# A change to a kernel

A Trainium2 kernel in raw Bass. Each change is traced through the code before it is run; then its result is given, and at the end why.

## The inputs

From the reference program:

~~~python
kernel_name = 'mk_macaron_d2_jaxref_r8_e247c4'
~~~

The reference program's inputs, by name, type and shape:

~~~text
L0_attn_x: float32 [4, 1024, 128]
L0_attn_router_w: float32 [128, 4]
L0_attn_in_w: float32 [4, 128, 772]
L0_attn_conv_w: float32 [4, 512, 4]
L0_attn_conv_b: float32 [4, 512]
L0_attn_dt_bias: float32 [4, 4]
L0_attn_A_log: float32 [4, 4]
L0_attn_D_skip: float32 [4, 4]
L0_attn_norm_w: float32 [4, 256]
L0_attn_out_w: float32 [4, 256, 128]
L0_ffn_w1s: float32 [128, 512]
L0_ffn_w2s: float32 [128, 512]
L0_ffn_w3s: float32 [512, 128]
L0_ffn_W1: float32 [8, 128, 512]
L0_ffn_W2: float32 [8, 128, 512]
L0_ffn_W3: float32 [8, 512, 128]
L0_ffn_Wg: float32 [128, 8]
L1_attn_w_q: float32 [16, 128]
L1_attn_b_q: float32 [16]
L1_attn_w_k: float32 [16, 128]
L1_attn_b_k: float32 [16]
L1_ffn_W1: float32 [8, 128, 512]
L1_ffn_b1: float32 [8, 512]
L1_ffn_W2: float32 [8, 512, 128]
L1_ffn_b2: float32 [8, 128]
L1_ffn_Wg: float32 [128, 8]
L1_ffn_bg: float32 [8]
~~~

## The kernel

This version passes the check below. Parts that the changes do not touch are left out, as marked.

~~~python
import numpy as np
import concourse.bass as bass
from concourse import mybir
from contextlib import ExitStack
F32 = mybir.dt.float32
BF16 = mybir.dt.bfloat16
I32 = mybir.dt.int32
U32 = mybir.dt.uint32
ALU = mybir.AluOpType
# ... lines 10 to 16 stand in the diff
TOK = BATCH * SEQ
NT = TOK // P
GRP = 4
NG = NT // GRP
NE = 8
FF = 512
FB = FF // P
# ... lines 24 to 27 left out
MEH = ME * MH
NM = ME + MEH
TAPS = 4
# ... lines 31 to 34 left out
        self.sem = ctx.enter_context(nc.semaphore(name))
        self.unit = unit
        self.base = self.lead = lead * unit
    def at(self, n):
        return n * self.unit + self.base
    def close(self, total):
        self.base += total * self.unit
class Bench:
# ... lines 43 to 47 left out
    def scope(self, stack):
        self.stages += 1
        tag = self.stages
        return lambda name, shape, dt=F32: stack.enter_context(self.nc.sbuf_tensor(f"{name}_{tag}", shape, dt))
    def counter(self, name, unit=1, lead=LEAD):
        if name not in self.counters:
            self.counters[name] = Signal(self.nc, self.ctx, name, unit, lead)
            self.new.append(self.counters[name])
        return self.counters[name]
    def settle(self, eng):
        eng.sem_inc(self.counters["settled"].sem, 1)
    def start(self):
        if self.new:
            with self.nc.Block() as block:
                @block.sync
                def _(sp):
                    for s in self.new:
                        if s.lead:
                            sp.sem_inc(s.sem, s.lead)
            self.new = []
def bcast(ap, axis, n):
    shape = list(ap.shape)
    return ap.unsqueeze(axis).to_broadcast(shape[:axis] + [n] + shape[axis:])
# ... lines 71 to 96 left out
def prepare(k, router, nr, loads, keep_rows):
    with ExitStack() as stack:
        back = k.scope(stack)("back", [P, NG, k.pending, GRP, D]) if k.pending else None
        normalised(k, back, router, nr, loads, keep_rows)
def normalised(k, back, router, nr, loads, keep_rows):
# ... lines 102 to 105 left out
    var_ready, rstd_ready, xn_ready = (k.counter(n) for n in ("prep_var_ready", "prep_rstd_ready", "prep_xn_ready"))
    own, pool_own = k.counter("prep_vector_step"), k.counter("prep_pool_step")
    transposed, xt_copied, routed, logits_kept = (
        k.counter(n) for n in ("prep_transposed", "prep_xt_copied", "prep_routed", "prep_logits_kept"))
    stored = k.counter("prep_stored", 16)
    returned = back_counters(k)
    xnT, stat, mv, rstd = k.xnT, k.stat, k.mv, k.rstd
# ... lines 113 to 115 left out
    with nc.Block() as block:
        @block.vector
        def _(dve):
            V = nc.vector
            def statistics(g):
# ... lines 121 to 128 left out
                ins.then_inc(var_ready.sem, 1)
            def normalise(g):
                r = g % 2
                dve.wait_ge(rstd_ready.sem, rstd_ready.at(g + 1))
# ... lines 133 to 136 left out
                ins.then_inc(xn_ready.sem, 1)
# ... lines 138 to 143 left out
        def _(pool):
            for g in range(NG):
                r = g % 2
                pool.wait_ge(var_ready.sem, var_ready.at(g + 1))
                pool.wait_ge(xn_ready.sem, xn_ready.at(g - 1))
                nc.gpsimd.tensor_tensor(rstd[:, r, :], mv[:, r, :, 1], k.eps[:, 0:GRP], ALU.add).then_inc(pool_own.sem, 1)
                pool.wait_ge(pool_own.sem, pool_own.at(g + 1))
                nc.gpsimd.tensor_tensor(rstd[:, r, :], rstd[:, r, :], k.minus_half[:, 0:GRP],
                                        ALU.pow).then_inc(rstd_ready.sem, 1)
        @block.sync
        def _(sp):
            bring_back(k, sp, top, back, returned)
            for dst, src in loads:
                sp.dma_start(dst, src, allow_slow_non_contiguous=True).then_inc(weights_in.sem, 16)
            if keep_rows:
                for g in range(NG):
                    sp.wait_ge(xn_ready.sem, xn_ready.at(g + 1))
                    sp.dma_start(rows[:, g * GRP:(g + 1) * GRP, :], xn[:, g * GRP:(g + 1) * GRP, :]).then_inc(stored.sem, 16)
                sp.wait_ge(stored.sem, stored.at(NG))
            sp.wait_ge(weights_in.sem, weights_in.at(len(loads)))
        @block.tensor
        def _(pe):
            def transpose(g):
                r = g % 2
                pe.wait_ge(xn_ready.sem, xn_ready.at(g + 1))
                pe.wait_ge(xt_copied.sem, xt_copied.at(g - 1))
                for j in range(GRP):
                    ins = nc.tensor.transpose(ps_t[:, r, j * P:(j + 1) * P], xn[:, g * GRP + j, :], k.ident[:, :])
                ins.then_inc(transposed.sem, 1)
            def score(g):
                r = g % 2
                pe.wait_ge(xt_copied.sem, xt_copied.at(g + 1))
                pe.wait_ge(logits_kept.sem, logits_kept.at(g - 1))
                for j in range(GRP):
                    ins = nc.tensor.matmul(ps_r[:, r, j * nr:(j + 1) * nr], xnT[:, (g * GRP + j) * P:(g * GRP + j + 1) * P],
                                           router, start=True, stop=True)
                ins.then_inc(routed.sem, 1)
            for g in range(NG + 1):
                if g < NG:
                    transpose(g)
                if g and nr:
                    score(g - 1)
        @block.scalar
        def _(act):
            def copy(g):
                act.wait_ge(transposed.sem, transposed.at(g + 1))
                nc.scalar.copy(xnT[:, g * GRP * P:(g + 1) * GRP * P], ps_t[:, g % 2, :]).then_inc(xt_copied.sem, 1)
            def keep(g):
                act.wait_ge(routed.sem, routed.at(g + 1))
                nc.scalar.copy(k.logits[:, g * GRP * nr:(g + 1) * GRP * nr], ps_r[:, g % 2, 0:GRP * nr]
                               ).then_inc(logits_kept.sem, 1)
            for g in range(NG + 1):
                if g < NG:
                    copy(g)
                if g and nr:
                    keep(g - 1)
# ... lines 200 to 209 left out
    k.first_added, k.added = k.counter("back_first_added"), k.counter("back_added")
    return [k.counter(f"back_returned{g}", 16) for g in range(NG)]
def bring_back(k, sp, top, back, returned):
# ... lines 213 to 215 left out
    for g in range(NG):
        for c in range(top):
            sp.dma_start(back[:, g, c], kept[:, c, g * GRP:(g + 1) * GRP, :]).then_inc(returned[g].sem, 16)
def take_back(k, dve, g, top, back, returned):
    if not top:
        return
    V = k.nc.vector
    dve.wait_ge(returned[g].sem, returned[g].at(top))
    if top == 1:
        xg = k.x[:, g * GRP * D:(g + 1) * GRP * D]
        V.scalar_tensor_tensor(xg, back[:, g, 0].rearrange("p j d -> p (j d)"), 0.5, xg,
                               ALU.mult, ALU.add).then_inc(k.added.sem, 1)
        dve.wait_ge(k.added.sem, k.added.at(g + 1))
# ... lines 229 to 237 left out
    ins.then_inc(k.added.sem, 1)
    dve.wait_ge(k.added.sem, k.added.at(g + 1))
# ... lines 240 to 247 left out
    V, eq, sel = k.nc.vector, k.by_expert[4], k.by_expert[c]
# ... lines 249 to 254 left out
    V, cnt, incl = k.nc.vector, k.rt[2], k.rt[3]
# ... lines 256 to 260 left out
    V = k.nc.vector
# ... lines 262 to 270 left out
    V, r4 = k.nc.vector, k.by_expert[4]
# ... lines 272 to 281 left out
    V = k.nc.vector
# ... lines 283 to 290 left out
def route(k, slots):
# ... lines 292 to 300 left out
    V = nc.vector
# ... lines 302 to 327 left out
        def _(act):
            act.wait_ge(weights.sem, weights.at(1))
            nc.scalar.activation(k.small[:, 0:NT], k.small[:, 0:NT], ACT.Exp).then_inc(expd.sem, 1)
            for n in range(NB):
                match_lanes(k, act, n, slots, top)
        @block.gpsimd
        def _(pool):
            for n in range(NB):
                match_tiles(k, pool, n, slots)
        @block.tensor
        def _(pe):
            pe.wait_ge(marks.sem, marks.at(1))
            nc.tensor.matmul(ps_rank, k.before[:, :], k.marks[:, :], start=True, stop=True)
            nc.tensor.matmul(ps_cnt, k.ones_bf[:, :], k.marks[:, :], start=True, stop=True).then_inc(counted.sem, 1)
            open_table(k, slots)
            for n in range(NB):
                place_tensor(k, pe, n, slots)
# ... lines 345 to 356 left out
    V, r = k.nc.vector, n % 2
# ... lines 358 to 365 left out
def match_lanes(k, act, n, slots, top):
# ... lines 367 to 369 left out
    k.nc.scalar.activation(k.oh_slot[:, r, :, 0:slots], k.match[:, r, :, 0:slots], ACT.Copy,
                           scale=k.lane[:, top - 1:top]).then_inc(k.lanes_put.sem, 1)
# ... lines 372 to 379 left out
    V, table, own = k.nc.vector, k.ps[:, 6, 0:2 * slots], k.place_own
# ... lines 381 to 404 left out
        ins = k.nc.tensor.matmul(k.ps[:, 6, 0:2 * slots], k.oh_lane[:, n % 2, j, :], k.oh_slot[:, n % 2, j, 0:2 * slots],
                                 start=False, stop=False, skip_group_check=True)
    ins.then_inc(k.placed.sem, 1)
def shared(k, shared_loads, expert_loads, slots, early):
    nc = k.nc
    place_counters(k)
    NU = NG * FB
    shared_in, expert_in = k.counter("shared_weights_in", 16), k.counter("expert_weights_in", 16)
    var_ready, rstd_ready, xn_ready = (k.counter(n) for n in ("prep_var_ready", "prep_rstd_ready", "prep_xn_ready"))
    own, pool_own = k.counter("prep_vector_step"), k.counter("prep_pool_step")
    transposed, xt_copied, routed, logits_kept = (
        k.counter(n) for n in ("prep_transposed", "prep_xt_copied", "prep_routed", "prep_logits_kept"))
    stored = k.counter("prep_stored", 16)
    route_own, marks, counted = (k.counter(f"route_{n}") for n in ("vector_step", "marks_ready", "counted"))
    up, acted, ready, down_done, added = (k.counter(f"shared_{n}") for n in ("up", "acted", "inner_ready", "down", "added"))
    gathered = [k.counter(f"slot_gathered{r}", 16, lead=0) for r in range(early)]
    w12, w3 = k.w12[:, NE, :], k.w3[:, NE]
    h1, h2, py = k.ps[:, 0:2, :], k.ps[:, 2:4, :], k.ps[:, 4:6, :]
# ... lines 423 to 425 left out
    stat, mv, rstd, x, xn, xnT = k.stat, k.mv, k.rstd, k.x, k.xn, k.xnT
    rows = k.xn_rows.rearrange("(p t) d -> p t d", t=NT)
    TURN = {0: 1, 1: 2, 2: 3, 3: 4, 4: 5, 6: 6, 8: 7}
# ... lines 429 to 432 left out
    with nc.Block() as block:
        @block.vector
        def _(dve):
# ... lines 436 to 446 left out
            def normalise(g):
# ... lines 448 to 453 left out
                ins.then_inc(xn_ready.sem, 1)
# ... lines 455 to 461 left out
            def add(g):
                dve.wait_ge(down_done.sem, down_done.at(g + 1))
                xg = x[:, g * GRP * D:(g + 1) * GRP * D]
                V.scalar_tensor_tensor(xg, py[:, g % 2, :], 0.5, xg, ALU.mult, ALU.add).then_inc(added.sem, 1)
# ... lines 466 to 502 left out
            dve.wait_ge(added.sem, added.at(NG))
            k.route_steps = do.n
        @block.gpsimd
        def _(pool):
            for g in range(NG):
                r = g % 2
                pool.wait_ge(var_ready.sem, var_ready.at(g + 1))
                pool.wait_ge(xn_ready.sem, xn_ready.at(g - 1))
                nc.gpsimd.tensor_tensor(rstd[:, r, :], mv[:, r, :, 1], k.eps[:, 0:GRP], ALU.add).then_inc(pool_own.sem, 1)
                pool.wait_ge(pool_own.sem, pool_own.at(g + 1))
                nc.gpsimd.tensor_tensor(rstd[:, r, :], rstd[:, r, :], k.minus_half[:, 0:GRP],
                                        ALU.pow).then_inc(rstd_ready.sem, 1)
            for n in range(NG):
                match_tiles(k, pool, n, slots)
            pool.wait_ge(stored.sem, stored.at(NG))
            pool.wait_ge(k.place_own.sem, k.place_own.at(5))
            for s in range(early):
                nc.gpsimd.indirect_dma_start(k.rows_in[:, s, :], None, k.xn_rows[:, :],
                                             bass.IndirectOffsetOnAxis(ap=k.slot_token[:, s:s + 1], axis=0)
                                             ).then_inc(gathered[s].sem, 16)
        @block.sync
        def _(sp):
            for dst, src in shared_loads:
                sp.dma_start(dst, src, allow_slow_non_contiguous=True).then_inc(shared_in.sem, 16)
            for dst, src in expert_loads:
                sp.dma_start(dst, src, allow_slow_non_contiguous=True).then_inc(expert_in.sem, 16)
            for g in range(NG):
                sp.wait_ge(xn_ready.sem, xn_ready.at(g + 1))
                sp.dma_start(rows[:, g * GRP:(g + 1) * GRP, :], xn[:, g * GRP:(g + 1) * GRP, :]).then_inc(stored.sem, 16)
            sp.wait_ge(stored.sem, stored.at(NG))
            sp.wait_ge(expert_in.sem, expert_in.at(len(expert_loads)))
        @block.tensor
        def _(pe):
            def turn(g):
                pe.wait_ge(xn_ready.sem, xn_ready.at(g + 1))
                pe.wait_ge(xt_copied.sem, xt_copied.at(g))
# ... lines 539 to 541 left out
            def score(g):
                pe.wait_ge(xt_copied.sem, xt_copied.at(g + 1))
# ... lines 544 to 548 left out
            def up_block(u):
# ... lines 550 to 552 left out
                if b == 0:
                    pe.wait_ge(xt_copied.sem, xt_copied.at(g + 1))
# ... lines 555 to 559 left out
            def down_group(g):
                r = g % 2
                pe.wait_ge(ready.sem, ready.at((g + 1) * FB))
                pe.wait_ge(added.sem, added.at(g - 1))
# ... lines 564 to 586 left out
        def _(act):
            def copy(g):
                act.wait_ge(transposed.sem, transposed.at(g + 1))
                nc.scalar.copy(xnT[:, g * GRP * P:(g + 1) * GRP * P], ps_t).then_inc(xt_copied.sem, 1)
            def keep(g):
                act.wait_ge(routed.sem, routed.at(g + 1))
                nc.scalar.copy(k.logits[:, g * GRP * NE:(g + 1) * GRP * NE], ps_s).then_inc(logits_kept.sem, 1)
            nc.scalar.activation(k.spare[:, 1:2], k.zero[:, 0:1], ACT.Gelu)
            copy(0)
            for u in range(NU):
                act.wait_ge(up.sem, up.at(u + 1))
                act.wait_ge(ready.sem, ready.at(u - 1))
                nc.scalar.activation(k.gl[:, u % 2, :], h1[:, u % 2, :], ACT.Gelu).then_inc(acted.sem, 1)
                if u in TURN:
                    copy(TURN[u])
                if u in SCORE:
                    keep(SCORE[u])
                if 17 <= u < 25:
                    match_lanes(k, act, u - 17, slots, 1)
# ... lines 606 to 617 left out
def experts(k, top, slots, early=0, by_token=False):
# ... lines 619 to 626 left out
    ps_t, py = k.ps[:, 0:2, 0:P], k.ps[:, 6:8, 0:D]
# ... lines 628 to 642 left out
    with nc.Block() as block:
        @block.gpsimd
        def _(pool):
            def gather(s):
                q = s % AHEAD
                if s >= AHEAD:
                    pool.wait_ge(transposed.sem, transposed.at(s - AHEAD + 1))
                nc.gpsimd.indirect_dma_start(k.rows_in[:, q, :], None, k.xn_rows[:, :],
                                             bass.IndirectOffsetOnAxis(ap=k.slot_token[:, s:s + 1], axis=0)
                                             ).then_inc(gathered[q].sem, 16)
            def scatter(s):
                pool.wait_ge(y_ready.sem, y_ready.at(s + 1))
                nc.gpsimd.indirect_dma_start(kept, bass.IndirectOffsetOnAxis(ap=k.slot_row[:, s:s + 1], axis=0),
                                             k.y[:, s % RING, :], None).then_inc(stored[s % RING].sem, 16)
            for t in range(slots + LEADS):
                if early <= t < slots:
                    gather(t)
                if t >= LEADS and not by_token:
                    scatter(t - LEADS)
            for q in range(RING):
                pool.wait_ge(stored[q].sem, stored[q].at((slots - q + RING - 1) // RING))
        @block.sync
        def _(sp):
            if by_token:
                for s in range(slots):
                    sp.wait_ge(y_ready.sem, y_ready.at(s + 1))
                    sp.dma_start(kept[s * P:(s + 1) * P, :], k.y[:, s % RING, :]).then_inc(stored[s % RING].sem, 16)
        @block.tensor
        def _(pe):
            def turn(s, q, n):
                pe.wait_ge(gathered[q].sem, gathered[q].at(n + 1))
                pe.wait_ge(gT_ready.sem, gT_ready.at(s - 1))
                nc.tensor.transpose(ps_t[:, q % 2, :], k.rows_in[:, q, :], k.ident[:, :]).then_inc(transposed.sem, 1)
# ... lines 676 to 708 left out
        def _(act):
            def weights(s, q, n, e):
                act.wait_ge(up_done.sem, up_done.at(s - 1))
                nc.scalar.copy(k.w_slot[:, q % 2, :], w_up[:, ds(e * wide, wide)]).then_inc(weights_ready.sem, 1)
            def rows(s, q, n):
                act.wait_ge(transposed.sem, transposed.at(s + 1))
                act.wait_ge(up_done.sem, up_done.at(s - 1))
                nc.scalar.copy(k.gT[:, q % 2, :], ps_t[:, q % 2, :]).then_inc(gT_ready.sem, 1)
# ... lines 717 to 720 left out
            def gelu_or_tanh(s, q, n, e):
                act.wait_ge(biased.sem, biased.at(s + 1))
                act.wait_ge(down_done.sem, down_done.at(s - 3))
                with act.If(e % 2 == 0):
                    nc.scalar.activation(k.inner_slot[:, q, :], k.hb[:, q, :], ACT.Gelu).then_inc(act_done.sem, 1)
                with act.Else():
                    nc.scalar.activation(k.inner_slot[:, q, :], k.hb[:, q, :], ACT.Tanh, scale=0.5).then_inc(act_done.sem, 1)
# ... lines 728 to 739 left out
        def _(dve):
            V = nc.vector
            def weights(s, q, n, e):
                dve.wait_ge(up_done.sem, up_done.at(s - 1))
                V.tensor_copy(k.w_slot[:, q % 2, 0:wide], w_up[:, ds(e * wide, wide)]).then_inc(weights_ready.sem, 1)
# ... lines 745 to 749 left out
            def bias(s, q, n, e):
                dve.wait_ge(up_done.sem, up_done.at(s + 1))
                V.tensor_tensor(k.hb[:, q, :].rearrange("p (b t) -> p b t", b=FB),
                                h1[:, q, :].rearrange("p (b t) -> p b t", b=FB),
                                bcast(k.b1[:, ds(e * FB, FB)], 2, P), ALU.add).then_inc(biased.sem, 1)
# ... lines 755 to 773 left out
            def step(at, expert):
# ... lines 775 to 781 left out
                else:
                    if at(1):
                        bias(*at(1), expert(1))
# ... lines 785 to 793 left out
        biased.close(slots)
    for q in range(AHEAD):
        gathered[q].close((slots - q + AHEAD - 1) // AHEAD)
# ... lines 797 to 807 stand in the diff
    w_turned, w_ready = k.counter("attn_w_turned"), k.counter("attn_w_ready")
    masks, zeros = k.counter("attn_masks"), k.counter("attn_zeros")
    projected, qk_ready = k.counter("attn_projected"), k.counter("attn_qk_ready")
    scored, summed, maxed, expd, turned, pt_ready, mixed, added = (
        k.counter(f"attn_{n}") for n in ("scored", "sum_inverted", "max_ready", "exp_done", "probs_turned",
                                        "probsT_ready", "mixed", "added"))
    own = k.counter("attn_vector_step")
    weights_in, bias_in = k.counter("weights_in", 16), k.counter("attn_bias_in", 16)
    stat_own, pool_own = k.counter("prep_vector_step"), k.counter("prep_pool_step")
# ... lines 817 to 828 stand in the diff
        keep, fill = S("keep", [P, P]), S("fill", [P, P])
        top, nmax, total, inv = S("top", [P, 2]), S("nmax", [P, 2]), S("total", [P, 8]), S("inv", [P, 2])
        shift = S("shift", [P, 2, GRP])
        x, xn, xnT, stat, mv, rstd = k.x, k.xn, k.xnT, k.stat, k.mv, k.rstd
        loads = [(wqk[:, 0, :], w["L1_attn_w_q"]), (wqk[:, 1, :], w["L1_attn_w_k"])]
        biases = [(bqk[0:QK, 0:1], w["L1_attn_b_q"].unsqueeze(1)), (bqk[0:QK, 1:2], w["L1_attn_b_k"].unsqueeze(1))]
        ps_s = [k.ps[:, 2 * r:2 * r + 2, :].rearrange("p b n -> p (b n)") for r in range(2)]
        ps_t = k.ps[:, 4:6, :].rearrange("p b n -> p (b n)")
        ps_o, ps_p = k.ps[:, 6, 0:D], k.ps[:, 7, :]
        def block_of(n):
            b, i = divmod(n, QB)
            q = (LAST if b == BATCH - 1 else ORDER)[i]
            return b, q, b * QB + q
# ... lines 842 to 847 stand in the diff
            if n > 0:
                eng.wait_ge(signal.sem, signal.at(n))
        k.start()
        with nc.Block() as block:
            @block.sync
# ... lines 853 to 858 stand in the diff
                def deviations(g):
                    r = g % 2
                    wait(pool, var_ready, g + 1)
                    wait(pool, xn_ready, g - 1)
                    G.tensor_tensor(rstd[:, r, :], mv[:, r, :, 1], k.eps[:, 0:GRP], ALU.add).then_inc(pool_own.sem, 1)
                    wait(pool, pool_own, g * 3 + 1)
                    G.tensor_tensor(rstd[:, r, :], rstd[:, r, :], k.minus_half[:, 0:GRP], ALU.pow).then_inc(pool_own.sem, 1)
                    wait(pool, pool_own, g * 3 + 2)
                    G.tensor_tensor(shift[:, r, :], rstd[:, r, :], mv[:, r, :, 0], ALU.mult).then_inc(pool_own.sem, 1)
                    wait(pool, pool_own, g * 3 + 3)
                    G.tensor_scalar(shift[:, r, :], shift[:, r, :], -1.0, None, ALU.mult).then_inc(rstd_ready.sem, 1)
                def fetch(g, c):
                    for t in range(g * GRP, (g + 1) * GRP):
                        G.indirect_dma_start(back[:, g, c, t % GRP, :], None, k.y_rows[0:SLOTS2 * P, :],
                                             bass.IndirectOffsetOnAxis(ap=k.pos[:, c * NT + t:c * NT + t + 1], axis=0)
                                             ).then_inc(returned[g].sem, 16)
                G.memset(bqk[:, :], 0.0).then_inc(masks.sem, 1)
                fetch(0, 0)
                fetch(0, 1)
                G.affine_select(out=keep[:, :], in_=k.ones[:, :], compare_op=ALU.is_ge, fill=0.0, base=0,
                                pattern=[[-1, P]], channel_multiplier=1).then_inc(masks.sem, 1)
                wait(pool, masks, 2)
                G.tensor_scalar(fill[:, :], keep[:, :], -1.0, 10000.0 / SCALE, ALU.add, ALU.mult).then_inc(masks.sem, 1)
# ... lines 882 to 893 stand in the diff
                def take(g, c):
                    if c == 0:
                        wait(dve, returned[g], 2 * GRP)
                    else:
                        wait(dve, k.first_added, g + 1)
                    for j in range(GRP):
                        t = g * GRP + j
                        xt = x[:, t * D:(t + 1) * D]
                        ins = V.scalar_tensor_tensor(xt, back[:, g, c, j, :], k.gate[:, c, t:t + 1], xt, ALU.mult, ALU.add)
                    ins.then_inc((k.added if c else k.first_added).sem, 1)
                def statistics(g):
                    r = g % 2
                    wait(dve, k.added, g + 1)
                    wait(dve, xn_ready, g - 1)
                    for j in range(GRP):
                        ins = V.bn_stats(stat[:, r, j, :], x[:, (g * GRP + j) * D:(g * GRP + j + 1) * D])
                    ins.then_inc(stat_own.sem, 1)
                    wait(dve, stat_own, g + 1)
# ... lines 912 to 917 stand in the diff
                    last = ps_s[r][:, q * P:(q + 1) * P]
                    wait(dve, scored, n + 1)
                    if n == 0:
# ... lines 921 to 929 left out
                def add(n):
# ... lines 931 to 936 left out
                    xt = x[:, t * D:(t + 1) * D]
                    V.scalar_tensor_tensor(xt, ps_o, inv[:, r:r + 1], xt, ALU.mult, ALU.add).then_inc(added.sem, 1)
# ... lines 939 to 942 left out
                for n in range(N + MIX + 1):
                    if n > MIX:
                        add(n - MIX - 1)
                    if n < N:
                        maximum(n)
                        if group_behind(FIRST, n) is not None:
                            take(group_behind(FIRST, n), 0)
                        if group_behind(SECOND, n) is not None:
# ... lines 951 to 962 stand in the diff
                def project(g):
# ... lines 964 to 969 stand in the diff
                    if n == 0:
                        wait(pe, zeros, 1)
                    wait(pe, expd, n - 1)
# ... lines 973 to 977 left out
                def turn(n):
# ... lines 979 to 981 left out
                    for c in range(q + 1):
                        ins = nc.tensor.transpose(ps_t[:, c * P:(c + 1) * P], probs[:, n % KEPT, c * P:(c + 1) * P],
                                                  k.ident[:, :])
                    ins.then_inc(turned.sem, 1)
                def mix(n):
                    b, q, _ = block_of(n)
                    wait(pe, pt_ready, n + 1)
                    wait(pe, added, n)
# ... lines 990 to 993 left out
                wait(pe, weights_in, len(loads))
                for i in range(2):
                    ins = nc.tensor.transpose(ps_p[:, i * QK:(i + 1) * QK], wqk[:, i, :], k.ident[0:QK, 0:QK])
                ins.then_inc(w_turned.sem, 1)
# ... lines 998 to 1010 stand in the diff
                        project(group_behind(PROJECT, n))
            @block.scalar
            def _(act):
                A = nc.scalar
                def norm(g):
                    r = g % 2
                    wait(act, rstd_ready, g + 1)
                    for j in range(GRP):
                        t = g * GRP + j
                        ins = A.activation(xn[:, t, :], x[:, t * D:(t + 1) * D], ACT.Identity,
                                           scale=rstd[:, r, j:j + 1], bias=shift[:, r, j:j + 1])
                    ins.then_inc(xn_ready.sem, 1)
                def copy_rows(g):
                    wait(act, transposed, g + 1)
                    A.copy(xnT[:, g * GRP * P:(g + 1) * GRP * P], ps_p).then_inc(xt_copied.sem, 1)
                def put(g):
                    wait(act, projected, g + 1)
                    wait(act, bias_in, len(biases))
# ... lines 1029 to 1034 stand in the diff
                    wait(act, maxed, n + 1)
                    wait(act, turned, n - KEPT + 1)
                    wait(act, added, n - 7)
                    A.activation(probs[:, n % KEPT, 0:width], ps_s[n % 2][:, 0:width], ACT.Exp, scale=SCALE,
                                 bias=nmax[:, n % 2:n % 2 + 1], accum_out=total[:, n % 8:n % 8 + 1]).then_inc(expd.sem, 1)
                def copy(n):
                    _, q, _ = block_of(n)
                    width = (q + 1) * P
                    wait(act, turned, n + 1)
                    wait(act, mixed, n - 1)
                    A.copy(pT[:, n % 2, 0:width], ps_t[:, 0:width]).then_inc(pt_ready.sem, 1)
                for dst, src in loads:
                    act.dma_start(dst, src).then_inc(weights_in.sem, 16)
                wait(act, masks, 1)
                for dst, src in biases:
                    act.dma_start(dst, src, allow_slow_non_contiguous=True).then_inc(bias_in.sem, 16)
                A.activation(wT[:, :, :], k.ones[:, :].rearrange("p (a n) -> p a n", a=2), ACT.Copy, scale=0.0
                             ).then_inc(w_ready.sem, 1)
                wait(act, w_turned, 1)
                wait(act, w_ready, 1)
                A.copy(wT[:, :, 0:QK], ps_p[:, 0:2 * QK].rearrange("p (a n) -> p a n", a=2)).then_inc(w_ready.sem, 1)
# ... lines 1056 to 1063 stand in the diff
                        if group_behind(NORM, n) is not None:
                            norm(group_behind(NORM, n))
                        if group_behind(ROWS, n) is not None:
# ... lines 1067 to 1074 stand in the diff
        w_turned.close(1)
        w_ready.close(2)
        masks.close(3)
        zeros.close(1)
        for s in (projected, qk_ready, stat_own, var_ready, rstd_ready, xn_ready, transposed, xt_copied):
# ... lines 1080 to 1082 left out
        k.added.close(NG)
        for s in returned:
            s.close(2 * GRP)
def mamba(k, w):
    nc = k.nc
    with ExitStack() as stack:
        S = k.scope(stack)
# ... lines 1090 to 1100 left out
        loads = [
# ... lines 1102 to 1116 left out
def mamba_units(k, m, S):
    nc = k.nc
    N = NT * MEH
# ... lines 1120 to 1123 left out
    NU, NB = NP * NJ, CW // P
    NQ = NU // GRP
    OPEN, ZLEAD, CLOSE = 1, 4, 6
# ... lines 1127 to 1142 left out
    consts, own, to_act, acted, a_ready, sums_ready, scaled, weighed, picked = (
# ... lines 1144 to 1169 left out
    def wait(eng, sig, n):
        if n > 0:
            eng.wait_ge(sig.sem, sig.at(n))
# ... lines 1173 to 1180 left out
    FIRST = 2 * EARLY_PIECES - PIECE
    steps = range(FIRST, NU + CLOSE + 1)
    ok = lambda u: 0 <= u < NU
    k.start()
    with nc.Block() as block:
        @block.tensor
        def _(pe):
# ... lines 1188 to 1241 left out
            def turn_unit(u):
                wait(pe, b["y2"], u + 1)
                wait(pe, b["added"], u)
# ... lines 1245 to 1298 left out
        def _(act):
            A = nc.scalar
            def begin(n):
# ... lines 1302 to 1305 left out
                inc(A.activation(cv[:, n % 2, :], piece(n), ACT.Identity, scale=m.cw[:, c, TAPS - 1:TAPS],
                                 bias=m.cb[:, c:c + 1]), a["started"])
# ... lines 1308 to 1342 left out
            wait(act, scaled, 2)
# ... lines 1344 to 1361 left out
            for g in range(NG):
                wait(act, rows_turned, g + 1)
                A.copy(m.rows[:, g * GRP * P:(g + 1) * GRP * P], k.ps[:, 6 + g % 2, :]).then_inc(rows_copied.sem, 1)
# ... lines 1365 to 1391 left out
        def _(dve):
            V = nc.vector
            def tap(n, i):
# ... lines 1395 to 1400 left out
                back = TAPS - 1 - i
# ... lines 1402 to 1444 left out
                inc(V.scalar_tensor_tensor(xt, bankO, gain[:, u // GRP % 2, u % GRP:u % GRP + 1], xt, ALU.mult, ALU.add), b["added"])
# ... lines 1446 to 1529 left out
        def _(pool):
            G = nc.gpsimd
# ... lines 1532 to 1555 left out
            def normalise(n):
# ... lines 1557 to 1560 left out
                wait(pool, b["added"], (n - 1) * GRP)
# ... lines 1562 to 1616 left out
def setup(k, w):
    nc = k.nc
    k.counter("settled")
    loads, made, own = k.counter("setup_loads", 16), k.counter("setup_made"), k.counter("setup_step")
    S = k.sb
    k.x, k.xnT = S("x", [P, NT * D]), S("xnT", [P, TOK])
    k.xn = S("xn", [P, NT, D])
    k.stat, k.mv, k.rstd = S("stat", [P, 2, GRP, 6]), S("mv", [P, 2, GRP, 2]), S("rstd", [P, 2, GRP])
    k.logits = S("logits", [P, NT * NM])
    k.ident, k.ones, k.zero = S("ident", [P, P]), S("ones", [P, P]), S("zero", [P, 1])
    k.ones_bf, k.zeros_bf, k.before = S("ones_bf", [P, P], BF16), S("zeros_bf", [P, 2 * SLOTS2], BF16), S("before", [P, P], BF16)
    k.nobody, k.iota, k.lane, k.tile_of = S("nobody", [P, 2, SLOTS2]), S("iota", [P, P]), S("lane", [P, 2]), S("tile_of", [P, 2 * NT])
    k.falling, k.carry, k.minus_half = S("falling", [P, NE]), S("carry", [P, NE * NT]), S("minus_half", [P, GRP])
    k.mw = S("mw", [P, NM])
    k.spare, k.eps = S("spare", [P, 4]), S("eps", [P, GRP])
# ... lines 1632 to 1642 left out
    k.wg0, k.wg1, k.bg = S("wg0", [P, NE]), S("wg1", [P, NE]), S("bg", [P, NE])
    k.ps = k.ctx.enter_context(nc.psum_tensor("ps", [P, 8, 512], F32))
    k.xn_rows = nc.dram_tensor("xn_rows", [TOK, D], F32, kind="Internal").ap()
# ... lines 1646 to 1655 left out
    with nc.Block() as block:
        @block.sync
        def _(sp):
            for dst, src in copies:
                sp.dma_start(dst, src, allow_slow_non_contiguous=True).then_inc(loads.sem, 16)
            sp.wait_ge(loads.sem, loads.at(len(copies)))
        @block.gpsimd
        def _(pool):
            G = nc.gpsimd
# ... lines 1665 to 1683 left out
        def _(dve):
            V = nc.vector
            do = Chain(dve, own)
            do(V.memset(k.ones_bf[:, :], 1.0))
            do(V.memset(k.zeros_bf[:, :], 0.0))
            do(V.memset(k.carry[:, :], 1.0))
            do(V.memset(k.carry[:, :].rearrange("p (e t) -> p e t", e=NE)[:, :, 0:1], 0.0))
def store(k, S, out):
# ... lines 1692 to 1694 left out
    back = S("back", [P, NG, top, GRP, D])
# ... lines 1696 to 1698 left out
    with nc.Block() as block:
        @block.vector
        def _(dve):
            for g in range(NG):
                take_back(k, dve, g, top, back, returned)
        @block.sync
        def _(sp):
            bring_back(k, sp, top, back, returned)
            for g in range(NG):
                sp.wait_ge(k.added.sem, k.added.at(g + 1))
                sp.dma_start(by_group[:, g], k.x[:, g * GRP * D:(g + 1) * GRP * D].rearrange("p (j d) -> p j d", j=GRP)
                             ).then_inc(out_stored.sem, 16)
            sp.wait_ge(out_stored.sem, out_stored.at(NG))
EARLY = 16
SLOTS1 = (TOK + NE * (P - 1)) // P
SLOTS2 = (2 * TOK + NE * (P - 1)) // P
def macaron(nc, w, out):
# ... lines 1716 to 1726 stand in the diff
    with ExitStack() as stack:
        S = k.scope(stack)
        k.w12, k.w3 = S("w12", [P, NE + 1, 2 * FF]), S("w3", [P, NE + 1, FB, D])
        k.gl, k.inner = S("gl", [P, 2, GRP * P]), S("inner", [P, 2, FB, GRP * P])
        k.rows_in, k.gT, k.w_slot = S("rows_in", [P, 16, D]), S("gT", [P, 2, P]), S("w_slot", [P, 2, 2 * FF])
        k.inner_slot, k.y = S("inner_slot", [P, 4, FF]), S("y", [P, 4, D])
        shared_loads = [
            (k.w12[:, NE, 0:FF], w["L0_ffn_w1s"]),
            (k.w12[:, NE, FF:2 * FF], w["L0_ffn_w2s"]),
            (k.w3[:, NE], w["L0_ffn_w3s"].rearrange("(b p) d -> p b d", p=P)),
        ]
        expert_loads = [
            (k.w12[:, 0:NE, 0:FF], w["L0_ffn_W1"].rearrange("e d f -> d e f")),
            (k.w12[:, 0:NE, FF:2 * FF], w["L0_ffn_W2"].rearrange("e d f -> d e f")),
            (k.w3[:, 0:NE].rearrange("p e b d -> p (e b) d"), w["L0_ffn_W3"].rearrange("e (b p) d -> p (e b) d", p=P)),
# ... lines 1742 to 1775 stand in the diff
        'L1_ffn_W1', 'L1_ffn_b1', 'L1_ffn_W2', 'L1_ffn_b2', 'L1_ffn_Wg', 'L1_ffn_bg']
def kernel(**inputs):
    import numpy as _np
# ... lines 1779 to 1787 left out
    out = nc.dram_tensor("out_x", (BATCH, SEQ, D), _mybir.dt.float32, kind="ExternalOutput").ap()
# ... lines 1789 to 1791 left out
~~~

## The check

Each version is built for the chip and then run in the instruction-level simulator with its race detector on. The run must end, and the outputs must be finite and agree with the reference within bounds. A version can fail by a data race, a semaphore race, a deadlock, NaN or inf, wrong values, a read of memory that it has not written, or a refusal by the build. The simulator fills memory that was never written with NaN and refuses most reads of bytes that still belong to an earlier tile.

## Change 1, to the kernel above

~~~diff
--- before.py
+++ after.py
@@ -10,7 +10,7 @@
 ACT = mybir.ActivationFunctionType
 AX = mybir.AxisListType
 ds = bass.ds
-STAGES = ("ffn0", "mamba", "ffn0", "ffn1", "attn", "ffn1")
+STAGES = ("ffn0", "mamba", "ffn0", "ffn1", "attn and ffn1")
 P = 128
 D = 128
 BATCH, SEQ = 4, 1024
@@ -797,11 +797,11 @@
     for q in range(RING):
         stored[q].close((slots - q + RING - 1) // RING)
     k.pending = top
-def attend(k, w):
+def attend(k, w, expert_loads):
     nc = k.nc
     QB = SEQ // P
     SCALE = float(QK) ** -0.5
-    ORDER, LAST = (3, 0, 2, 1, 7, 4, 6, 5), (3, 1, 2, 7, 6, 4, 5, 0)
+    ORDER, LAST = (3, 0, 2, 1, 7, 4, 6, 5), (3, 0, 2, 1, 7, 6, 5, 4)
     N = BATCH * QB
     TURN, MIX, KEPT = 2, 3, 4
     HALF = P // 2
@@ -817,12 +817,21 @@
     var_ready, rstd_ready, xn_ready, transposed, xt_copied = (
         k.counter(n) for n in ("prep_var_ready", "prep_rstd_ready", "prep_xn_ready", "prep_transposed", "prep_xt_copied"))
     back_counters(k)
-    returned = [k.counter(f"attn_fetched{g}", 16, lead=0) for g in range(NG)]
+    returned = [k.counter(f"slot_gathered{g}", 16, lead=0) for g in range(NG)]
     assert k.pending == 2
     k.pending = 0
+    expert_in, scaled = k.counter("expert_weights_in", 16), k.counter("attn_weights_scaled")
+    next_stat, next_var, next_pool, next_rstd, next_xn, next_turned, next_copied = (
+        k.counter(f"next_{n}") for n in ("vector_step", "var_ready", "pool_step", "rstd_ready", "xn_ready", "transposed",
+                                         "xt_copied"))
+    next_scored, next_kept = k.counter("prep_routed"), k.counter("prep_logits_kept")
+    next_stored = [k.counter("prep_stored", 16), k.counter("next_stored", 16)]
+    xn_rows = k.xn_rows.rearrange("(p t) d -> p t d", t=NT)
     with ExitStack() as stack:
         S = k.scope(stack)
         back = S("back", [P, NG, 2, GRP, D])
+        rows2, stat2, mv2 = S("rows2", [P, 2, GRP, D]), S("stat2", [P, 2, GRP, 6]), S("mv2", [P, 2, GRP, 2])
+        rstd2, shift2 = S("rstd2", [P, 2, GRP]), S("shift2", [P, 2, GRP])
         wqk, wT, bqk = S("wqk", [QK, 2, D]), S("wT", [P, 2, HALF]), S("bqk", [P, 2])
         qT, kT = S("qT", [P, TOK]), S("kT", [P, TOK])
         probs, pT = S("probs", [P, KEPT, SEQ]), S("pT", [P, 2, SEQ])
@@ -842,6 +851,10 @@
         FIRST, SECOND, STATISTICS, NORM, ROWS, PROJECT = (
             {4 * g - back[min(g, 3) - 1]: g for g in range(1, NG)}
             for back in ((3, 4, 6), (3, 4, 5), (3, 4, 5), (2, 3, 4), (2, 2, 3), (1, 1, 2)))
+        AGAIN = {4 * g + 7: g for g in range(NG)}
+        NORM2, ROWS2, SCORE2 = ({n + back: g for n, g in AGAIN.items()} for back in (2, 4, 5))
+        END = 4 * NG + 9
+        SCALE2 = 20
         def group_behind(when, n):
             return when.get(n)
         def wait(eng, signal, n):
@@ -853,6 +866,15 @@
             def _(sp):
                 wait(sp, weights_in, len(loads))
                 wait(sp, bias_in, len(biases))
+                wait(sp, added, GRP)
+                for dst, src in expert_loads:
+                    sp.dma_start(dst, src, allow_slow_non_contiguous=True).then_inc(expert_in.sem, 16)
+                for g in range(NG):
+                    wait(sp, next_xn, g + 1)
+                    sp.dma_start(xn_rows[:, g * GRP:(g + 1) * GRP, :], rows2[:, g % 2]).then_inc(next_stored[g % 2].sem, 16)
+                for r in range(2):
+                    wait(sp, next_stored[r], NG // 2)
+                wait(sp, expert_in, len(expert_loads))
             @block.gpsimd
             def _(pool):
                 G = nc.gpsimd
@@ -882,12 +904,27 @@
                 fetch(1, 0)
                 deviations(0)
                 fetch(1, 1)
+                def next_deviations(g):
+                    r = g % 2
+                    wait(pool, next_var, g + 1)
+                    wait(pool, next_xn, g - 1)
+                    G.tensor_tensor(rstd2[:, r, :], mv2[:, r, :, 1], k.eps[:, 0:GRP], ALU.add).then_inc(next_pool.sem, 1)
+                    wait(pool, next_pool, g * 3 + 1)
+                    G.tensor_tensor(rstd2[:, r, :], rstd2[:, r, :], k.minus_half[:, 0:GRP], ALU.pow).then_inc(next_pool.sem, 1)
+                    wait(pool, next_pool, g * 3 + 2)
+                    G.tensor_tensor(shift2[:, r, :], rstd2[:, r, :], mv2[:, r, :, 0], ALU.mult).then_inc(next_pool.sem, 1)
+                    wait(pool, next_pool, g * 3 + 3)
+                    G.tensor_scalar(shift2[:, r, :], shift2[:, r, :], -1.0, None, ALU.mult).then_inc(next_rstd.sem, 1)
                 for g in range(1, NG):
                     if g + 1 < NG:
                         fetch(g + 1, 0)
                     deviations(g)
+                    if g >= 3:
+                        next_deviations(g - 3)
                     if g + 1 < NG:
                         fetch(g + 1, 1)
+                for g in range(NG - 3, NG):
+                    next_deviations(g)
             @block.vector
             def _(dve):
                 V = nc.vector
@@ -912,6 +949,17 @@
                     for j in range(GRP):
                         ins = V.bn_aggr(mv[:, r, j, :], stat[:, r, j, :])
                     ins.then_inc(var_ready.sem, 1)
+                def next_statistics(g):
+                    r = g % 2
+                    wait(dve, added, 4 * g + 4)
+                    wait(dve, next_rstd, g - 1)
+                    for j in range(GRP):
+                        ins = V.bn_stats(stat2[:, r, j, :], x[:, (g * GRP + j) * D:(g * GRP + j + 1) * D])
+                    ins.then_inc(next_stat.sem, 1)
+                    wait(dve, next_stat, g + 1)
+                    for j in range(GRP):
+                        ins = V.bn_aggr(mv2[:, r, j, :], stat2[:, r, j, :])
+                    ins.then_inc(next_var.sem, 1)
                 def maximum(n):
                     _, q, _ = block_of(n)
                     r = n % 2
@@ -951,12 +999,20 @@
                             take(group_behind(SECOND, n), 1)
                         if group_behind(STATISTICS, n) is not None:
                             statistics(group_behind(STATISTICS, n))
+                    if group_behind(AGAIN, n) is not None:
+                        next_statistics(group_behind(AGAIN, n))
+                    if n == SCALE2:
+                        wait(dve, expert_in, len(expert_loads))
+                        for e in range(1, NE, 2):
+                            V.tensor_scalar(k.w2[:, e], k.w2[:, e], 0.5, None, ALU.mult).then_inc(scaled.sem, 1)
                 wait(dve, added, N)
+                wait(dve, scaled, NE // 2)
             @block.tensor
             def _(pe):
                 def rows(g):
                     wait(pe, xn_ready, g + 1)
                     wait(pe, qk_ready, g)
+                    wait(pe, next_kept, g - 3)
                     for j in range(GRP):
                         ins = nc.tensor.transpose(ps_p[:, j * P:(j + 1) * P], xn[:, g * GRP + j, :], k.ident[:, :])
                     ins.then_inc(transposed.sem, 1)
@@ -964,6 +1020,19 @@
                     wait(pe, xt_copied, g + 1)
                     nc.tensor.matmul(ps_p, wT[:, :, :].rearrange("p a n -> p (a n)"),
                                      xnT[:, g * GRP * P:(g + 1) * GRP * P], start=True, stop=True).then_inc(projected.sem, 1)
+                def next_rows(g):
+                    wait(pe, next_xn, g + 1)
+                    wait(pe, qk_ready, min(g + 4, NG))
+                    wait(pe, next_kept, g)
+                    for j in range(GRP):
+                        ins = nc.tensor.transpose(ps_p[:, j * P:(j + 1) * P], rows2[:, g % 2, j, :], k.ident[:, :])
+                    ins.then_inc(next_turned.sem, 1)
+                def next_scores(g):
+                    wait(pe, next_copied, g + 1)
+                    for j in range(GRP):
+                        ins = nc.tensor.matmul(ps_p[:, j * NE:(j + 1) * NE], xnT[:, (g * GRP + j) * P:(g * GRP + j + 1) * P],
+                                               k.wg1[:, :], start=True, stop=True)
+                    ins.then_inc(next_scored.sem, 1)
                 def score(n):
                     b, q, t = block_of(n)
                     wait(pe, qk_ready, 2 * b + (1 if q < GRP else 2))
@@ -998,13 +1067,17 @@
                 wait(pe, w_ready, 2)
                 rows(0)
                 project(0)
-                for n in range(N + MIX):
+                for n in range(END):
                     if n < N:
                         score(n)
                     if 0 <= n - TURN < N:
                         turn(n - TURN)
-                    if n >= MIX:
+                    if 0 <= n - MIX < N:
                         mix(n - MIX)
+                    if group_behind(ROWS2, n) is not None:
+                        next_rows(group_behind(ROWS2, n))
+                    if group_behind(SCORE2, n) is not None:
+                        next_scores(group_behind(SCORE2, n))
                     if n < N and group_behind(ROWS, n) is not None:
                         rows(group_behind(ROWS, n))
                     if n < N and group_behind(PROJECT, n) is not None:
@@ -1029,6 +1102,22 @@
                     cols = slice(g * GRP * P, (g + 1) * GRP * P)
                     A.activation(qT[:, cols], ps_p, ACT.Identity, bias=bqk[:, 0:1])
                     A.activation(kT[0:HALF, cols], ps_p[HALF:, :], ACT.Identity, bias=bqk[0:HALF, 1:2]).then_inc(qk_ready.sem, 1)
+                def next_norm(g):
+                    r = g % 2
+                    wait(act, next_rstd, g + 1)
+                    wait(act, next_stored[r], g // 2)
+                    wait(act, next_turned, g - 1)
+                    for j in range(GRP):
+                        t = g * GRP + j
+                        ins = A.activation(rows2[:, r, j, :], x[:, t * D:(t + 1) * D], ACT.Identity,
+                                           scale=rstd2[:, r, j:j + 1], bias=shift2[:, r, j:j + 1])
+                    ins.then_inc(next_xn.sem, 1)
+                def next_copy(g):
+                    wait(act, next_turned, g + 1)
+                    A.copy(xnT[:, g * GRP * P:(g + 1) * GRP * P], ps_p).then_inc(next_copied.sem, 1)
+                def next_keep(g):
+                    wait(act, next_scored, g + 1)
+                    A.copy(k.logits[:, g * GRP * NE:(g + 1) * GRP * NE], ps_p[:, 0:GRP * NE]).then_inc(next_kept.sem, 1)
                 def exponential(n):
                     _, q, _ = block_of(n)
                     width = (q + 1) * P
@@ -1056,8 +1145,8 @@
                 norm(0)
                 copy_rows(0)
                 put(0)
-                for n in range(N + TURN):
-                    if n >= TURN:
+                for n in range(END):
+                    if 0 <= n - TURN < N:
                         copy(n - TURN)
                     if n < N:
                         exponential(n)
@@ -1067,8 +1156,21 @@
                             copy_rows(group_behind(ROWS, n))
                         if group_behind(PROJECT, n) is not None:
                             put(group_behind(PROJECT, n))
+                    if group_behind(NORM2, n) is not None:
+                        next_norm(group_behind(NORM2, n))
+                    if group_behind(ROWS2, n) is not None:
+                        next_copy(group_behind(ROWS2, n))
+                    if group_behind(SCORE2, n) is not None:
+                        next_keep(group_behind(SCORE2, n))
         weights_in.close(len(loads))
         bias_in.close(len(biases))
+        expert_in.close(len(expert_loads))
+        scaled.close(NE // 2)
+        for s in (next_stat, next_var, next_rstd, next_xn, next_turned, next_copied, next_scored, next_kept):
+            s.close(NG)
+        for s in next_stored:
+            s.close(NG // 2)
+        next_pool.close(3 * NG)
         for s in (scored, summed, maxed, expd, turned, pt_ready, mixed, added):
             s.close(N)
         own.close(3 * N)
@@ -1716,11 +1818,8 @@
     with ExitStack() as ctx:
         k = Bench(nc, ctx)
         setup(k, w)
-        for i, stage in enumerate(STAGES):
-            if stage == "ffn1":
-                ffn1(k, w, by_token=STAGES[i + 1:i + 2] == ("attn",))
-            else:
-                {"ffn0": ffn0, "attn": attend, "mamba": mamba}[stage](k, w)
+        for stage in STAGES:
+            {"ffn0": ffn0, "ffn1": ffn1, "attn and ffn1": attend_and_ffn1, "mamba": mamba}[stage](k, w)
         with ExitStack() as stack:
             store(k, k.scope(stack), out)
 def ffn0(k, w):
@@ -1742,34 +1841,44 @@
         ]
         shared(k, shared_loads, expert_loads, SLOTS1, EARLY)
         experts(k, 1, SLOTS1, EARLY)
-def ffn1(k, w, by_token):
+def ffn1_weights(k, S, w):
+    k.w1, k.w2 = S("w1", [P, NE, FF]), S("w2", [P, NE, FB, D])
+    k.b1, k.b2 = S("b1", [P, NE * FB]), S("b2", [P, NE * D])
+    return [
+        (k.w1[:, :, :], w["L1_ffn_W1"].rearrange("e d f -> d e f")),
+        (k.b2[:, :], w["L1_ffn_b2"].rearrange("e d -> (e d)").unsqueeze(0).to_broadcast([P, NE * D])),
+        (k.w2[:, :].rearrange("p e b d -> p (e b) d"), w["L1_ffn_W2"].rearrange("e (b p) d -> p (e b) d", p=P)),
+        (k.b1[:, :], w["L1_ffn_b1"].rearrange("e (b p) -> p (e b)", p=P)),
+    ]
+def ffn1_passes(k, S, by_token, scale):
     nc = k.nc
+    k.rows_in, k.gT, k.w_slot = S("rows_in", [P, 8, D]), S("gT", [P, 2, P]), S("w_slot", [P, 2, FF])
+    k.inner_slot, k.hb, k.y = S("inner_slot", [P, 4, FF]), S("hb", [P, 4, FF]), S("y", [P, 4, D])
     done = k.counter("router_biased")
+    steps = 1 + (NE // 2 if scale else 0)
+    k.start()
+    with nc.Block() as block:
+        @block.vector
+        def _(dve):
+            l3 = k.logits[:, 0:NT * NE].rearrange("p (t e) -> p t e", e=NE)
+            nc.vector.tensor_tensor(l3, l3, bcast(k.bg[:, :], 1, NT), ALU.add).then_inc(done.sem, 1)
+            if scale:
+                for e in range(1, NE, 2):
+                    nc.vector.tensor_scalar(k.w2[:, e], k.w2[:, e], 0.5, None, ALU.mult).then_inc(done.sem, 1)
+            dve.wait_ge(done.sem, done.at(steps))
+    done.close(steps)
+    route(k, SLOTS2)
+    experts(k, 2, SLOTS2, by_token=by_token)
+def ffn1(k, w):
     with ExitStack() as stack:
         S = k.scope(stack)
-        k.w1, k.w2 = S("w1", [P, NE, FF]), S("w2", [P, NE, FB, D])
-        k.b1, k.b2 = S("b1", [P, NE * FB]), S("b2", [P, NE * D])
-        k.rows_in, k.gT, k.w_slot = S("rows_in", [P, 8, D]), S("gT", [P, 2, P]), S("w_slot", [P, 2, FF])
-        k.inner_slot, k.hb, k.y = S("inner_slot", [P, 4, FF]), S("hb", [P, 4, FF]), S("y", [P, 4, D])
-        loads = [
-            (k.w1[:, :, :], w["L1_ffn_W1"].rearrange("e d f -> d e f")),
-            (k.b2[:, :], w["L1_ffn_b2"].rearrange("e d -> (e d)").unsqueeze(0).to_broadcast([P, NE * D])),
-            (k.w2[:, :].rearrange("p e b d -> p (e b) d"), w["L1_ffn_W2"].rearrange("e (b p) d -> p (e b) d", p=P)),
-            (k.b1[:, :], w["L1_ffn_b1"].rearrange("e (b p) -> p (e b)", p=P)),
-        ]
-        prepare(k, k.wg1[:, :], NE, loads, True)
-        k.start()
-        with nc.Block() as block:
-            @block.vector
-            def _(dve):
-                l3 = k.logits[:, 0:NT * NE].rearrange("p (t e) -> p t e", e=NE)
-                nc.vector.tensor_tensor(l3, l3, bcast(k.bg[:, :], 1, NT), ALU.add).then_inc(done.sem, 1)
-                for e in range(1, NE, 2):
-                    nc.vector.tensor_scalar(k.w2[:, e], k.w2[:, e], 0.5, None, ALU.mult).then_inc(done.sem, 1)
-                dve.wait_ge(done.sem, done.at(1 + NE // 2))
-        done.close(1 + NE // 2)
-        route(k, SLOTS2)
-        experts(k, 2, SLOTS2, by_token=by_token)
+        prepare(k, k.wg1[:, :], NE, ffn1_weights(k, S, w), True)
+        ffn1_passes(k, S, True, True)
+def attend_and_ffn1(k, w):
+    with ExitStack() as stack:
+        S = k.scope(stack)
+        attend(k, w, ffn1_weights(k, S, w))
+        ffn1_passes(k, S, False, False)
 _INS = ['L0_attn_x', 'L0_attn_router_w', 'L0_attn_in_w', 'L0_attn_conv_w', 'L0_attn_conv_b', 'L0_attn_dt_bias',
         'L0_attn_A_log', 'L0_attn_D_skip', 'L0_attn_norm_w', 'L0_attn_out_w', 'L0_ffn_w1s', 'L0_ffn_w2s', 'L0_ffn_w3s',
         'L0_ffn_W1', 'L0_ffn_W2', 'L0_ffn_W3', 'L0_ffn_Wg', 'L1_attn_w_q', 'L1_attn_b_q', 'L1_attn_w_k', 'L1_attn_b_k',
~~~

### Trace

1. The diff, in order.
- `STAGES`: the last two stages merge into "attn and ffn1".
- `attend` gains `expert_loads`. `LAST` becomes (3,0,2,1,7,6,5,4).
- `returned` moves to semaphores `slot_gathered{g}`. New counters are `expert_in`, `scaled` and `next_*`, and `prep_routed`, `prep_logits_kept` and `prep_stored` are reused.
- New SBUF: `rows2`, `stat2`, `mv2`, `rstd2`, `shift2`. New tables: `AGAIN`, `NORM2`, `ROWS2`, `SCORE2`, `END`, `SCALE2`.
- SP: expert loads and row stores. Pool: `next_deviations`. Vector: `next_statistics` and the scaling of `w2`. PE: `next_rows` and `next_scores` in `ps_p` (bank 7), plus a wait in `rows`. ACT: `next_norm`, `next_copy`, `next_keep`.
- Closes are added. `ffn1` splits into `ffn1_weights`, `ffn1_passes` and `attend_and_ffn1`.

2. Constants: TOK=4096, NT=32, NG=8, N=32. `AGAIN` keys are 7,11,...,35. `NORM2` is 9..37, `ROWS2` 11..39, `SCORE2` 12..40. `END`=41 gives n=0..40, so the last score at 40 is issued. The vector loop `range(N + MIX + 1)` ends at 35, so the statistics of group 7 are issued. The guards `0 <= n - TURN < N` and `0 <= n - MIX < N` keep the old work at 32 trips.

3. Does `wait(dve, added, 4 * g + 4)` really mean that group g of x is final? The count is by order, so the first 4g+4 blocks must be tiles 0..4g+3. `ORDER` gives 3,0,2,1 then 7,4,6,5. The new `LAST` gives 3,0,2,1 then 7,6,5,4. The old one put 7 fourth and 0 last, which would have broken this; the new one does not. At vector n=4g+7 `add(4g+3)` has just been issued, so the wait is on work already ahead of it.

4. Does the new `LAST` read kT early? `score` waits `2 * b + (1 if q < GRP else 2)`. For b=3, n=24 needs 7 and n=28 needs 8; `put(7)` is at ACT n=26. Closed.

5. Bank 7, on PE. `ROWS` are at 2,6,9,13,17,21,25 and `PROJECT` at 3,7,10,14,18,22,26. Middle sequence: rows3@9, project3@10, next_rows0@11, next_scores0@12, rows4@13, project4@14, next_rows1@15.
- `next_rows(0)` waits `qk_ready` 4, which is `put(3)` done reading.
- `next_scores(0)` waits `next_copied` 1.
- `rows(4)` waits `next_kept` 1 through `wait(pe, next_kept, g - 3)`, and `qk_ready` 4.
- Last: rows7@25 waits `next_kept` 4 (scores3@24). next_rows4@27 waits `qk_ready` 8 by `min(g + 4, NG)`. next_rows7@39 waits `next_kept` 7.

Each PE write is behind the previous ACT read, which also keeps two engines off one bank × quadrant, as the PSUM skill page requires. The four score matmuls use `start=True, stop=True` on separate columns; nothing accumulates afterwards, so clearing bits on the bank loses no data.

6. `xnT` is overwritten by `next_copy(g)`. Its old reader is `project(g)`, and ACT itself waited `projected` in `put(g)`. `next_scores(g)` waits for the copy. Closed.

7. `rows2[:, r]`: the writer `next_norm(g)` waits `next_stored[r]` for g//2 and `next_turned` g-1. For g=2 that is one store on semaphore 0 (group 0) and the transposes of groups 0 and 1. For g=7 it is three stores on semaphore 1 (1,3,5) and seven transposes. Two semaphores by parity leave one store in flight per semaphore, which satisfies the DMA page's warning about shared counts. The end waits are 4 on each, and `s.close(NG // 2)` matches.

8. Small buffers. `next_statistics(g)` waits `next_rstd` g-1, so Pool has finished both reads of `mv2` for g-2. `next_deviations(g)` waits `next_xn` g-1, so ACT has read `rstd2` and `shift2` of g-2. Pool waits `g * 3 + 1`, `+2`, `+3` between dependent steps, three `next_pool` increments per group; `close(3 * NG)` agrees. The same-engine bn_stats to bn_aggr dependency has `wait(dve, next_stat, g + 1)`. All operands are SBUF, so Pool touches no PSUM.

9. Could Pool block a fetch that the vector needs first? At Pool g=3: `fetch(4,0)`, `deviations(3)`, `next_deviations(0)`, `fetch(4,1)`. The third needs `next_var` 1, from vector n=7. `take(4,0)`, which needs all eight fetches, is at 4*4-6=10. `deviations(3)` needs `statistics(3)`, also at n=7 and before `next_statistics(0)`. For Pool iteration 7, `next_deviations(4)` needs vector n=23 and `next_xn` 3 (ACT 17), while `norm(7)` at ACT 24 needs only `deviations(7)`, earlier. The tail, 5..7, waits vector 27,31,35 and ACT 25,29 for `next_xn` 5 and 6 to be reached. No cycle.

10. ACT and PE against each other: `next_norm(g)` is at ACT 4g+9, `next_rows(g)` at PE 4g+11, `next_copy` at ACT 4g+11, scores at PE 4g+12, keep at ACT 4g+12. At ACT 4g+12 `norm(g+4)` comes before `next_keep(g)`; it needs statistics from vector 4g+11. PE `rows(g+4)` at 4g+13 needs both. Every dependency points backwards or to the other engine's same trip without a return edge.

11. Step 9 gave `next_xn` imprecisely: `next_deviations(7)` waits count 6, `next_norm(5)` at ACT 29; `next_deviations(6)` waits 5, at ACT 25. The finding stands.

12. Expert weights. SP waits `added` 4 (vector n=7), then issues four DMAs. Vector at n=20 waits `expert_in` for all four, then scales e=1,3,5,7; `wait(dve, scaled, NE // 2)` and `close(NE // 2)` fit four increments. SP does not need the vector beyond n=7 for the loads, so the wait at 20 is met. `ffn1_passes(k, S, False, False)` gives steps=1, so `w2` is not halved twice. The first `ffn1` passes True for scale, and `by_token` is True then False as before.

13. Semaphore reuse. `slot_gathered{g}` with `lead=0` agrees with `shared`; each takes 8 fetches and closes `2 * GRP`. `experts` closes its own counts. All new counters are created before `k.start()`. Net new semaphores: nine made, eight `attn_fetched` gone. The full count cannot be formed.

14. Data for the later passes. `k.logits` columns g*32..g*32+31 are all written, `xn_rows` gets all eight groups, and `w1`, `w2`, `b1`, `b2` come from SP. `xn_rows` has no reader in `attend`; fetches read `y_rows`. The norm is x*rstd - mean*rstd, a rounding-level difference if the elided `normalise` subtracts first. `back` in the table generators is local to them, so `fetch` still sees the tensor.

15. Space. Weights: 16384+16384+128+4096=36992 B. `attend`: back 32768, qT and kT 32768, probs 16384, pT 8192, rows2 4096, about 3 KB small: about 97200. Together about 131 KiB, against ≈208 KiB usable by the SBUF skill page. Persistent x, xnT, xn take 48 KiB; the rest is partly elided. About 29 KiB remain for it, while the printed small tensors come to a few KiB. The total cannot be closed, and it is a remaining risk.

16. Weighing: no printed line yields a race, cycle or wrong count. The riskiest access is the shared bank 7, closed by `wait(pe, next_kept, g - 3)` with `wait(pe, qk_ready, min(g + 4, NG))`; next is the count-based x read, closed by the new `LAST`. Residual doubt lies in space and elided lines. The forecast is a pass.

Verdict before the run: it passes the check (chance of passing: 84 in 100).

### Result

The version passed the check. It also gave the right result on a Trainium2 chip.

## Why change 1 passed

A near version failed with a semaphore race:

~~~text
SemaphoreRace: Activation (I-23419) waits for semaphore $121 prep_stored >= 464, which can be met by SP (I-21463) (incremented it to 464) and also by SP (I-21465) (incremented it to 480): on hardware the wait may pass after either.
~~~

From that version to this one:

~~~diff
--- before.py
+++ after.py
@@ -802,5 +802,5 @@
     QB = SEQ // P
     SCALE = float(QK) ** -0.5
-    ORDER, LAST = (3, 0, 2, 1, 7, 4, 6, 5), (3, 1, 2, 7, 6, 4, 5, 0)
+    ORDER, LAST = (3, 0, 2, 1, 7, 4, 6, 5), (3, 0, 2, 1, 7, 6, 5, 4)
     N = BATCH * QB
     TURN, MIX, KEPT = 2, 3, 4
@@ -825,5 +825,6 @@
         k.counter(f"next_{n}") for n in ("vector_step", "var_ready", "pool_step", "rstd_ready", "xn_ready", "transposed",
                                          "xt_copied"))
-    next_scored, next_kept, next_stored = k.counter("prep_routed"), k.counter("prep_logits_kept"), k.counter("prep_stored", 16)
+    next_scored, next_kept = k.counter("prep_routed"), k.counter("prep_logits_kept")
+    next_stored = [k.counter("prep_stored", 16), k.counter("next_stored", 16)]
     xn_rows = k.xn_rows.rearrange("(p t) d -> p t d", t=NT)
     with ExitStack() as stack:
@@ -871,6 +872,7 @@
                 for g in range(NG):
                     wait(sp, next_xn, g + 1)
-                    sp.dma_start(xn_rows[:, g * GRP:(g + 1) * GRP, :], rows2[:, g % 2]).then_inc(next_stored.sem, 16)
-                wait(sp, next_stored, NG)
+                    sp.dma_start(xn_rows[:, g * GRP:(g + 1) * GRP, :], rows2[:, g % 2]).then_inc(next_stored[g % 2].sem, 16)
+                for r in range(2):
+                    wait(sp, next_stored[r], NG // 2)
                 wait(sp, expert_in, len(expert_loads))
             @block.gpsimd
@@ -1104,5 +1106,5 @@
                     r = g % 2
                     wait(act, next_rstd, g + 1)
-                    wait(act, next_stored, g - 1)
+                    wait(act, next_stored[r], g // 2)
                     wait(act, next_turned, g - 1)
                     for j in range(GRP):
@@ -1165,6 +1167,8 @@
         expert_in.close(len(expert_loads))
         scaled.close(NE // 2)
-        for s in (next_stat, next_var, next_rstd, next_xn, next_turned, next_copied, next_scored, next_kept, next_stored):
+        for s in (next_stat, next_var, next_rstd, next_xn, next_turned, next_copied, next_scored, next_kept):
             s.close(NG)
+        for s in next_stored:
+            s.close(NG // 2)
         next_pool.close(3 * NG)
         for s in (scored, summed, maxed, expd, turned, pt_ready, mixed, added):
~~~

The easiest place to break is the reuse of `rows2[:, r]`: `next_norm(g)` overwrites the half that the store of group g-2 reads. The near version counted all eight stores on the single `prep_stored` and waited `wait(act, next_stored, g - 1)`. Nothing holds back the store of group g-1 until the store of group g-2 has finished, so both can be in flight. The message says this: the Activation wait for 464 can be met by the SP increment to 464 or the one to 480. The DMA skill page gives the rule: engines finish independently, so two DMAs in flight that share a semaphore can fill a wait's count before the first has landed.

This version increments `next_stored[g % 2]` and waits `wait(act, next_stored[r], g // 2)`. On one parity the next store, of group g, is issued only after `wait(sp, next_xn, g + 1)`. That increment comes from `next_norm(g)`, which has already waited for the store of group g-2. So each semaphore has at most one store in flight and each waited value has one source. Each takes four stores, as `s.close(NG // 2)` and `wait(sp, next_stored[r], NG // 2)` count. Which groups I-21463 and I-21465 belong to is not printed; likely g-2 and g-1.

The trace in hindsight. The forecast was right. Step 7 decided it: the parity semaphores leave "one store in flight per semaphore", which is what the near version's message turns on. Two counts in step 7 are false. For g=2, "the transposes of groups 0 and 1": `wait(act, next_turned, g - 1)` asks for 1, group 0 alone. For g=7, "seven transposes": it asks for 6. Group g-2 is still covered both times, so the conclusion stands. Step 1 lists `expert_in` among the new counters, but its semaphore `expert_weights_in` is already made in `shared`; the nine of step 13 rightly leave it out. The final ranking in step 16 puts bank 7 and the x read first and leaves out the store reuse, where the near version failed. The pass settles the space doubt of steps 15 and 16, the semaphore count left open in step 13, and the elided lines as far as the check goes.

To carry over. When DMA stores from a two-half buffer gate its reuse, check whether the next store can be in flight on the same semaphore as the awaited one; a semaphore per half works when the next store on it is issued only after that wait.
